# A change to a kernel

A Trainium2 kernel in Tile. Each change is traced through the code before it is run; then its result is given, and at the end why.

## The inputs

From the reference program:

~~~python
kernel_name = 'mk_seq_postln_d1_jaxref_r4_fa05a4'
~~~

The reference program's inputs, by name, type and shape:

~~~text
L0_attn_x: float32 [8, 1024, 256]
L0_attn_Wq: float32 [256, 256]
L0_attn_bq: float32 [256]
L0_attn_Wk: float32 [256, 256]
L0_attn_bk: float32 [256]
L0_attn_Wv: float32 [256, 256]
L0_attn_bv: float32 [256]
L0_attn_Wo: float32 [256, 256]
L0_attn_bo: float32 [256]
L0_ffn_router_w0: float32 [256, 32]
L0_ffn_wg0: float32 [32, 256, 128]
L0_ffn_wu0: float32 [32, 256, 128]
L0_ffn_wd0: float32 [32, 128, 256]
L0_ffn_router_w1: float32 [256, 32]
L0_ffn_wg1: float32 [32, 256, 128]
L0_ffn_wu1: float32 [32, 256, 128]
L0_ffn_wd1: float32 [32, 128, 256]
~~~

## The kernel

This version passes the check below. Parts that the changes do not touch are left out, as marked.

~~~python
from collections import defaultdict
from contextlib import ExitStack, nullcontext
import numpy as np
import concourse.bass as bass
import concourse.tile as tile
from concourse import mybir
from concourse.bass import ds, ts
from concourse.masks import make_identity
from concourse._compat import with_exitstack
F32 = mybir.dt.float32
F32R = mybir.dt.float32r
BF16 = mybir.dt.bfloat16
I32 = mybir.dt.int32
U32 = mybir.dt.uint32
AF = mybir.ActivationFunctionType
ALU = mybir.AluOpType
AX = mybir.AxisListType
P = 128
B, L, D = 8, 1024, 256
H, DH = 16, 16
E, HID, TOPK = 32, 128, 2
NG = H // 4
NTB = L // P
NT = B * NTB
NV = B * 2 * NG
CAP = B * L
BLK = 128
NBLK = B * L * TOPK // BLK + E
LEVELS = (2, 4, 6, 7, 8)
DONE = {b: (b * L * TOPK + E * (BLK - 1)) // BLK for b in LEVELS}
EARLY = ((B - 1) * L * TOPK - E * (BLK - 1)) // BLK
RUN = NBLK - E // 2
NOWHERE = 1 << 22
EPS = 1e-5
SPB = 2 * NG * NTB
NS = B * SPB
LEAD = 5
FIRST = 3
DMA = 4
MAX, TABLES, TAIL, MAKE, SCATTER, PARTS = range(6)
RATES = {"pe": (0.28, 0.7), "dve": (0.14, 0.8), "act": (0.2, 0.8), "pool": (1.25, 1.5)}
LAST_RATES = {**RATES, "dve": (0.28, 0.8)}
END_RATES = {"pe": (0.4, 0.7), "dve": (1.0, 1.0), "act": (0.3, 0.8), "pool": (1.25, 1.5)}
BLOCK_RATES = {"pe": (0.35, 0.7), "dve": (0.42, 0.8), "act": (0.4, 0.8), "pool": (0.31, 1.1)}
PINNED = True
KQ = 96
QPARTS = (0, 1, 2, 0, 1, 0)
KPARTS = (0, 0, 0, 1, 1, 2)
def bc(ap, axis, n):
    ap = ap.unsqueeze(axis)
    shape = list(ap.shape)
    shape[axis] = n
    return ap.to_broadcast(shape)
@with_exitstack
def postln_attn_moe_kernel(ctx: ExitStack, tc: tile.TileContext, x, xt, w, small, bo, wgu0, wd0, wgu1, wd1,
                           rope, out):
    nc = tc.nc
    PSUM = bass.MemoryType.PSUM
    const = ctx.enter_context(tc.tile_pool(name="const", bufs=1))
    dram = ctx.enter_context(tc.tile_pool(name="dram", bufs=1, space=bass.MemoryType.DRAM))
    xs = [dram.tile([E * CAP, D], F32, name=f"xs{g}") for g in range(2)]
    md = [dram.tile([E * CAP, 2], F32, name=f"md{g}") for g in range(2)]
    yk = [dram.tile([2 * B * L + NBLK * BLK, D], F32, name=f"yk{g}") for g in range(2)]
    yd = dram.tile([B * L, D], F32, name="yd")
    qd = [dram.tile([H, 2, 6, DH // 2, L], BF16, name=f"qd{i}") for i in range(2)]
    kd = [dram.tile([H, 2, 6, DH // 2, L], BF16, name=f"kd{i}") for i in range(2)]
    avd = [dram.tile([H, 32, L], F32, name=f"avd{i}") for i in range(2)]
    rzd = [dram.tile([P, 64], F32, name=f"rzd{i}") for i in range(2)]
    xv = x.rearrange("b l d -> (b l) d").rearrange("(t p) d -> p t d", p=P)
    ydv = yd.rearrange("(t p) d -> p t d", p=P)
    order = tc.keep_in_program_order
    def load(dst, src):
        return order(nc.sync.dma_start(dst, src))
    class InOrder:
        pinned = False
        def __init__(self, engine):
            self.engine, self.last = engine, {}
        def __getattr__(self, name):
            f = getattr(self.engine, name)
            def traced(*a, **k):
                i = f(*a, **k)
                self.last.pop("other", None)
                self.last["other"] = i.ins
                return order(i) if InOrder.pinned else i
            return traced
    pe, act, dve, gps = (InOrder(e) for e in (nc.tensor, nc.scalar, nc.vector, nc.gpsimd))
    def scatter_rows(kind, out, rows, src):
        last = [i for k, i in gps.last.items() if k != kind]
        with tc.issue_after(last[-1]) if last else nullcontext():
            ins = nc.gpsimd.indirect_dma_start(out=out[:, :], out_offset=bass.IndirectOffsetOnAxis(ap=rows, axis=0),
                                               in_=src, in_offset=None).ins
        gps.last.pop(kind, None)
        gps.last[kind] = ins
        return ins
    ident = const.tile([P, P], F32, name="ident")
    make_identity(nc, ident)
    epsc = const.tile([P, 1], F32, name="epsc")
    nc.vector.memset(epsc, EPS)
    iota_e = const.tile([P, E], F32, name="iota_e")
    nc.gpsimd.iota(iota_e, pattern=[[1, E]], base=0, channel_multiplier=0,
                   allow_small_or_imprecise_dtypes=True)
    iota_p = const.tile([P, 1], F32, name="iota_p")
    nc.gpsimd.iota(iota_p, pattern=[[1, 1]], base=0, channel_multiplier=1,
                   allow_small_or_imprecise_dtypes=True)
    count = const.tile([P, 2 * E], F32, name="count")
    nc.vector.memset(count, 0.0)
    make, attn, after, rest, final = (ExitStack() for _ in range(5))
    def pool(stack, name, bufs, side="left", **kw):
        return stack.enter_context(tc.tile_pool(name=name, bufs=bufs, side=side, **kw))
    t2, t4 = pool(rest, "t2", 3, "right"), pool(rest, "t4", 4, "right")
    t1, w4 = pool(after, "t1", 1, "right"), pool(after, "w4", 4, "right")
    a1, a2, a3 = (pool(attn, f"a{i}", i, "right") for i in (1, 2, 3))
    qs, ks, vt, free = [None] * 3, [None] * 3, [None] * 2, {}
    def ring(stack, i):
        r = pool(stack, f"ring{i}", 1, "right")
        qs[i] = r.tile([KQ + 3, 4, 512], BF16, name=f"qs{i}")
        ks[i] = r.tile([KQ + 3, 2, 4, 512], BF16, name=f"ks{i}")
    def values_of(stack, i):
        vt[i] = pool(stack, f"vt{i}", 1, "right").tile([P, NTB, H, DH + 1], F32, name=f"vt{i}")
# ... lines 120 to 123 left out
        free[step] = ExitStack()
        what(free[step], i)
    wpool = pool(make, "wpool", 1)
    cs = wpool.tile([P, 2, L], F32, name="cs")
    wqT, wkT = ([wpool.tile([P, 2, 2, P], F32R, name=f"w{n}T{i}") for i in range(2)] for n in "qk")
    wvT = [wpool.tile([P, 2, D], F32R, name=f"wvT{i}") for i in range(2)]
    bqc = wpool.tile([P, 2], F32, name="bqc")
    bkc = wpool.tile([P, 2], F32, name="bkc")
    zero = wpool.tile([P, D], F32, name="zero")
    nowhere = wpool.tile([P, E, 2], F32, name="nowhere")
    identb = a1.tile([P, P], BF16, name="identb")
    nc.vector.tensor_copy(identb, ident)
    woT = [t1.tile([P, 2, D], F32R, name=f"woT{i}") for i in range(2)]
    wr = t1.tile([P, 2, 2 * E], F32, name="wr")
    bob = t1.tile([P, D], F32, name="bob")
    iota_k = t1.tile([P, 2], F32, name="iota_k")
    nc.gpsimd.iota(iota_k, pattern=[[1, 2]], base=0, channel_multiplier=0,
                   allow_small_or_imprecise_dtypes=True)
    onesb = t1.tile([P, P], BF16, name="onesb")
    nc.vector.memset(onesb, 1.0)
    before = t1.tile([P, P], BF16, name="before")
# ... lines 145 to 147 left out
    iota_t = t1.tile([P, NT], F32, name="iota_t")
# ... lines 149 to 156 left out
    def ps2(name):
        return p2.tile([P, 2, 512], F32, tag="p2", name=name)
    def bank(name, dt=F32):
        return p1.tile([P, 512], dt, tag="p1", name=name)
    xin = {}
    def load_x(b, half):
        xin[b, half] = w4k.tile([P, 2, 512], F32, tag="xin", name=f"xin{b}_{half}")
        load(xin[b, half], xt[b, half])
    def split(hi, lo, src):
        nc.scalar.copy(hi, src)
        nc.vector.tensor_tensor(lo, src, hi, ALU.subtract)
    av = pa.tile([P, 512], F32, name="av")
    nc.vector.memset(av, 0.0)
    with tc.tile_pool(name="wload", bufs=1) as wl:
        wn = wl.tile([P, 4, 2, D], F32, name="wn")
# ... lines 172 to 174 left out
        sm = wl.tile([P, 6], F32, name="sm")
# ... lines 176 to 178 left out
        bo1 = wl.tile([P, D], F32, name="bo1")
# ... lines 180 to 185 left out
        for n, dst in enumerate((wkT, wqT, wvT, woT)):
            split(*(t if n >= 2 else t.rearrange("p c a m -> p c (a m)") for t in dst), wn[:, n])
        bvr = wl.tile([P, 2, P], F32, name="bvr")
# ... lines 189 to 191 left out
        ps = ps2("psbo")
# ... lines 193 to 203 left out
    def zeros(g, q):
        def first(a):
            return a.rearrange("(e n) d -> n e d", e=E)[0:P]
        load(first(xs[g])[:, ts(q, 8), :], bc(zero, 1, 8))
        if q == 0:
            load(first(md[g]), nowhere)
    xT, raw, pt = {}, {}, {}
    def products(out, lhs, rhs, part):
        steps = [(i, j, c) for i, j in ((0, 0), (0, 1), (1, 0)) for c in range(2)]
        for n, (i, j, c) in enumerate(steps):
            if n % part == 0:
                yield int(n > 0), dict(pe=0.64)
            pe.matmul(out, lhs(i, c), rhs(j, c), start=n == 0, stop=n == len(steps) - 1)
    def split_x(b, half, eng):
        x = xin.pop((b, half))
        hi, lo = xT[b, half] = [xp.tile([P, 2, 512], F32R, tag=f"xT{i}", name=f"xT{b}_{half}_{i}") for i in range(2)]
        for c in range(2):
            yield 1, dict(act=0.5)
            act.copy(hi[:, c, :], x[:, c, :])
        for c in range(2):
            yield 1, dict(pool=1.2)
            eng.tensor_tensor(lo[:, c, :], x[:, c, :], hi[:, c, :], ALU.subtract)
    def project_qk(b, op, half):
        r = raw[b, op, half] = rp.tile([P, 2, 512], F32, tag="raw", name=f"raw{b}_{op}_{half}")
        x = xT[b, half]
        w, bias = ((wqT, bqc), (wkT, bkc))[op]
        for a in range(2):
            yield 1, dict(bank=1)
            ps = bank(f"psqk{b}_{op}_{half}_{a}")
            yield from products(ps, lambda i, c: w[i][:, c, a, :], lambda j, c: x[j][:, c, :], 3)
            yield 0, dict(act=0.57, bank=-1)
            act.activation(r[:, a, :], ps, AF.Identity, bias=bias[:, a : a + 1])
    def project_v(b, half):
        x = xT[b, half]
        for t in (0, 2):
            yield 1, dict(bank=1)
            ps = bank(f"psv{b}_{half}_{t}").rearrange("p (t d) -> p t d", t=2)
            for k in range(2):
                yield k, {}
                yield from products(ps[:, k, :], lambda i, c: x[i][:, c, ts(t + k, P)], lambda j, c: wvT[j][:, c, :], 6)
            yield 0, dict(act=0.48, bank=-1)
            act.copy(vt[b % 2][:, ds(half * 4 + t, 2), :, 0:DH], ps.rearrange("p t (h i) -> p t h i", h=H))
    def rotate(b, op, half, eng):
        r = raw.pop((b, op, half))
        t = w4k.tile([P, 2, 512], F32, tag="rt", name=f"rt{b}_{op}_{half}")
        h, m, l = pt[b, op, half] = [ptp.tile([P, 2, 512], BF16, tag="pt", name=f"pt{b}_{op}_{half}_{i}")
                                     for i in range(3)]
        cos, sin = (cs[:, i, ts(half, 512)] for i in range(2))
        for dst, by in ((t, sin), (r, cos)):
# ... lines 253 to 259 left out
        for dst, a, b in ((m, r, h), (r, r, h), (l, r, m)):
            yield 0, dict(pool=2.1)
            eng.tensor_tensor(dst, a, b, ALU.subtract)
    def store_parts(b, op, half, heads=range(H)):
        src = pt[b, op, half]
        dst, parts = ((qd, QPARTS), (kd, KPARTS))[op]
        rows = ds(heads.start * 8, len(heads) * 8)
        for i in sorted(range(6), key=lambda i: parts[i]):
            load(dst[b % 2][heads.start : heads.stop, half, i], src[parts[i]][rows].rearrange("p a t -> p (a t)"))
    def unit(v):
        b, i = divmod(v, 2 * NG)
        return b, *divmod(i, NG)
    def load_stack(v, op):
        b, half, g = unit(v)
        src, dst = ((qd, qs[v % 3]), (kd, ks[v % 3]))[op]
        for i in range(2) if op else (half,):
            load(dst[0:KQ, i] if op else dst[0:KQ],
                 src[b % 2][ts(g, 4), i].rearrange("h b i (a t) -> (b i a) h t", a=2))
    negm = {}
    def max_tile(m):
        v, k = divmod(m, 2 * NTB)
        t, j = divmod(k, 4)
        if k == 0:
            negm[v] = a2.tile([P, 4, NTB // 2], F32, tag="negm", name=f"negm{v}")
        ps = ps2(f"psm{v}_{k}")
        for c in range(2):
            pe.matmul(ps[:, c, :], qs[v % 3][0:KQ, j, ts(t, P)],
                      ks[v % 3][0:KQ, c, j, :], start=True, stop=True)
        dve.tensor_reduce(negm[v][:, j, t : t + 1], ps.rearrange("p a n -> p (a n)"), AX.X,
                          ALU.max, negate=True)
    def finish_max(v):
        yield 0, {}
        n = negm.pop(v)
        p = a2.tile([P, 3, 4, NTB // 2], BF16, tag="negp", name=f"negp{v}")
# ... lines 294 to 301 left out
        ps = bank(f"psn{v}", BF16)[0:48, 0:P]
        pe.transpose(ps, p.rearrange("p s j t -> p (s j t)"), identb)
        yield 0, dict(act=0.16, bank=-1)
        nm = a2.tile([48, P], BF16, tag="nm", name=f"nm{v}")
# ... lines 306 to 308 left out
    def score(v, c, j, wide):
        if j == 0:
            es[v, c] = a3.tile([P, 4, 512], F32, tag="es", name=f"es{v}_{c}")
        if wide and j % 2:
            return
        n = 2 if wide else 1
        name = f"pss{v}_{c}_{j}"
        ps = ps2(name) if wide else bank(name).rearrange("p (n q) -> p n q", n=1)
        for i in range(n):
            pe.matmul(ps[:, i, :], ks[v % 3][:, c // 4, j + i, ts(c % 4, P)], qs[v % 3][:, j + i, :], start=True, stop=True)
        act.activation(es[v, c][:, j : j + n, :], ps, AF.Exp, scale=DH ** -0.5)
    def values(v, c):
        b, half, g = unit(v)
        e = es.pop((v, c))
        for j in range(4):
            pe.matmul(av[ds(32 * j, DH + 1), :], vt[b % 2][:, c, 4 * g + j, :], e[:, j, :],
                      start=(c == 0), stop=(c == NTB - 1))
    def keep_values(v, c):
        b, half, g = unit(v)
        if c == NTB - 1:
            ev = a2.tile([P, 512], F32, tag="ev", name=f"ev{v}")
            act.copy(ev, av)
            left["act"] = min(left["act"] - 0.48, 0)
            load(avd[b % 2][ts(g, 4), :, ts(half, 512)], ev)
# ... lines 333 to 337 left out
        eng.tensor_single_scalar(t.bitcast(I32), v.bitcast(I32), 1, op=ALU.logical_shift_right)
# ... lines 339 to 350 left out
    NH = NTB // 2
    S = 2 * NH
    def tail(b, half):
        nm = f"{b}_{half}"
        tiles = ds(b * NTB + half * NH, NH)
        def small(pool, shape, tag, dt=F32):
            return pool.tile(shape, dt, tag=tag, name=f"{tag}{nm}")
        side, on = (gps, "pool") if b < B - 1 else (dve, "dve")
        def cost(us):
            return {on: us * (2 if on == "pool" else 1)}
        copy, cp = (act.copy, "act") if b < B - 1 else (dve.tensor_copy, "dve")
        yield 0, {}
        src = avd[b % 2][:, :, ts(half, 512)]
# ... lines 364 to 368 left out
        last = (b, half) == (B - 1, 1)
        keep = pool(final, "t2b", 1) if last else t2
        rows = small(keep, [P, NH, D], "rows")
# ... lines 372 to 391 left out
        st = small(t1, [P, NH, 6], "bst")
# ... lines 393 to 478 left out
        ps = bank(f"psk{nm}")
# ... lines 480 to 498 left out
        if last:
            flow(SCATTER, 2 * (NS + 1 + EARLY), scatter(b, rows, mt, spos, (1,)))
    def scatter(b, rows, mt, spos, groups):
        yield 1, {}
        for g in groups:
            for dst, name in ((xs, "rows"), (md, "meta")):
                for t in range(NH):
                    for k in range(2):
                        yield (t == 0 and k == 0), dict(pool=1.04)
                        i = (t * 2 + g) * 2 + k
                        sca = scatter_rows("rows", dst[g], spos[:, i : i + 1],
                                           rows[:, t, :] if dst is xs else mt[:, t, g, k, :])
                        tc.declare_no_dep(sca, group=f"{name}{g}", reason="each row has a slot of its own")
                        tc.add_to_no_dep_group(f"{name}{g}", sca)
                        if b == B - 1 and g == 0:
                            tc.declare_no_dep(sca, group="early", reason="these blocks were full before")
                            tc.add_to_no_dep_group("late", sca)
    E2 = 2 * E
    upto, same = (t1.tile([E2, E2], F32, name=n) for n in ("upto", "same"))
    grp = t1.tile([E2, 2, P], F32, name="grp")
    iota_b, ind, pos = (t1.tile([E2, NBLK], F32, name=n) for n in ("iota_b", "ind", "pos"))
    base_e, up = (t1.tile([E2, 1], F32, name=n) for n in ("base_e", "up"))
    nc.gpsimd.memset(upto, 1.0)
    nc.gpsimd.affine_select(out=upto, in_=upto, compare_op=ALU.is_ge, fill=0.0, base=0,
                            pattern=[[1, E2]], channel_multiplier=-1)
    nc.gpsimd.memset(upto[0:E, E:E2], 0.0)
    nc.gpsimd.memset(grp, 0.0)
    nc.gpsimd.memset(same, 0.0)
    for g in range(2):
        nc.gpsimd.memset(grp[ts(g, E), g, :], 1.0)
        nc.gpsimd.memset(same[ts(g, E), ts(g, E)], 1.0)
    nc.gpsimd.iota(iota_b, pattern=[[1, NBLK]], base=0, channel_multiplier=0,
                   allow_small_or_imprecise_dtypes=True)
    nc.gpsimd.iota(base_e, pattern=[[1, 1]], base=0, channel_multiplier=CAP,
                   allow_small_or_imprecise_dtypes=True)
    nc.vector.tensor_scalar_add(base_e[E:E2], base_e[E:E2], float(-E * CAP))
    nc.vector.memset(up[0:E], 0.0)
    nc.vector.memset(up[E:E2], float(BLK - 1))
    table, used = {}, []
    def numbers(nm, what, src, n, row, dst):
        yield 1, dict(pe=0.5, bank=1)
        ps = bank(f"pst{nm}{what}")[:, 0 : 2 * NBLK].rearrange("p (g n) -> p g n", g=2)
        for g in range(len(dst)):
            pe.matmul(ps[:, g, 0:n], grp[:, g, :], src[:, 0:n], start=True, stop=True)
        yield 0, dict(dve=0.5, bank=-1)
        for g, (d, i) in enumerate(dst):
            dve.tensor_scalar(d, ps[row, g, i:n], *{"e": (1.0 / CAP, 0.0), "r": (1.0, 0.0), "o": (1.0, float(BLK))}[what],
                              op0=ALU.mult, op1=ALU.add)
    def tables(level):
        last = level == len(LEVELS) - 1
        cols = t1.tile([E2, 8], F32, tag="cols", name=f"cols{level}")
        cnt, nb, ends, first, off, lim = (cols[:, i : i + 1] for i in range(6))
        nbi = t1.tile([E2, 1], I32, tag="nbi", name=f"nbi{level}")
        upto_now = t1.tile([E2, 1], F32, tag=f"used{level % 2}", name=f"used{level}")
        t, i, p = (t1.tile([E2, NBLK], F32, tag=f"r{i}", name=f"r{level}_{i}") for i in range(3))
        if level == 0:
            i, p = ind, pos
        yield 0, dict(dve=0.5)
        dve.tensor_tensor(t[:, 0:E2], count[0:E2], ident[0:E2, 0:E2], ALU.mult)
        dve.tensor_reduce(cnt, t[:, 0:E2], AX.X, ALU.add)
        yield 0, dict(dve=0.4)
        if last:
            dve.tensor_scalar_add(nbi, cnt, float(BLK - 1))
        else:
            dve.tensor_tensor(nbi, cnt, up, ALU.add)
        dve.tensor_single_scalar(nbi, nbi, BLK.bit_length() - 1, op=ALU.logical_shift_right)
        yield 0, dict(dve=0.3)
        dve.tensor_copy(upto_now, nbi)
        if used:
            dve.tensor_tensor(nb, upto_now, used[-1], ALU.subtract)
        yield 1, dict(pe=0.1, bank=1)
        ps = bank(f"pse{level}")[0:E2, 0:1]
        pe.matmul(ps, upto, nb if used else upto_now, start=True, stop=not used)
        if used:
            pe.matmul(ps, same, used[-1], start=False, stop=True)
        yield 0, dict(dve=0.4, bank=-1)
        dve.tensor_copy(ends, ps)
# ... lines 576 to 578 left out
        yield 0, dict(dve=0.6)
        dve.tensor_scalar(t, iota_b, ends, None, op0=ALU.is_ge)
        dve.tensor_scalar(p, iota_b, off if used else first, float(BLK), op0=ALU.subtract, op1=ALU.mult)
        yield 0, dict(dve=0.6)
# ... lines 583 to 595 left out
        if last:
# ... lines 597 to 604 left out
            dve.tensor_tensor(t, i, t, ALU.add)
            def places(tab, row):
                return [(tab[row, EARLY:NBLK], EARLY), (tab[row, NBLK : 2 * NBLK], 0)]
            for what, src, tab, row in (("e", i, table["br"], slice(0, 1)), ("r", t, table["br"], slice(32, 33)),
# ... lines 609 to 611 left out
            dve.tensor_copy(table["run"], table["o"][0:1, RUN : 2 * NBLK : NBLK])
    todo = defaultdict(list)
    def at(step, task):
        todo[step].append(task)
    flows, now = [], [-1 << 20]
    left = defaultdict(float, bank=1)
    def flow(priority, slot, gen):
        f = [priority, slot, {}, gen]
        flows.append(f)
        flows.sort(key=lambda f: f[0])
        advance(f, max(slot, now[0]))
    def advance(f, slot):
        try:
            gap, f[2] = next(f[3])
            f[1] = slot + gap
        except StopIteration:
            flows[:] = [i for i in flows if i is not f]
    def run(slot, rates):
        now[0] = slot
        for e, (rate, most) in rates.items():
            left[e] = min(left[e] + rate, most)
        while True:
            for f in list(flows):
                need = f[2]
                if need.get("bank", 0) > 0 and f[0] > MAX and flows[0][0] == MAX:
                    continue
                if f[1] <= slot and all(left[e] > 0 for e, t in need.items() if t > 0 and (f[0] > MAX or e == "bank")):
                    for e, t in need.items():
                        left[e] -= t
                    for e in ("dve", "act"):
                        left[e] += need.get("pe", 0)
                    advance(f, slot)
                    break
            else:
                return
    def make_parts(b, op, half):
        yield from rotate(b, op, half, gps)
        yield DMA // 2, {}
        store_parts(b, op, half)
        if (b, op, half) == (B - 1, 0, 1):
            make.close()
    def make_qkv(b):
        for half in range(2):
            yield from split_x(b, half, gps)
            yield 2, {}
        for op, half in ((1, 0), (1, 1), (0, 0), (0, 1)):
            yield from project_qk(b, op, half)
            flow(PARTS, 0, make_parts(b, op, half))
            if op == 0:
                yield from project_v(b, half)
# ... lines 662 to 677 left out
    def through(gen):
        for _ in gen:
            pass
# ... lines 681 to 696 left out
    for i in range(8):
        g, q = divmod(i, 4)
        at(8 * i, lambda g=g, q=q: zeros(g, q))
    weights = ((wgu0, wd0), (wgu1, wd1))
    wts = [[None, None], [None, None]]
    def open_weights(stack, g, i, side):
        shape, n = (([P, E, 2, 2, HID], 2), ([P, E, D], 4))[i]
        t = wts[g][i] = pool(stack, f"we{g}_{i}", 1, side).tile(shape, F32, name=f"we{g}_{i}")
        if i == 0:
            t = t.rearrange("p e i j f -> p e (i j f)")
        return [lambda q=q: load(t[:, ts(q, n)], weights[g][i][:, ts(q, n)]) for q in range(E // n)]
    mp, ex = {}, [ExitStack() for _ in range(2)]
    def open_tables():
        kp = pool(ctx, "kp", 1)
        table["far"] = kp.tile([P, 1], F32, name="far")
        nc.gpsimd.memset(table["far"], float(NOWHERE))
        table["br"] = kp.tile([33, 2 * NBLK], I32, name="br")
        table["run"] = kp.tile([1, 2], I32, name="run")
        table["o"] = kp.tile([P, 2 * NBLK], BF16, name="tab")
    def open_experts():
        for n in (2, 3, 4, 9):
            mp[n] = pool(ctx, f"m{n}", n)
        for i, part in enumerate(open_weights(ex[0], 0, 0, "left")):
            at(NS - 2 * SPB // NG + 2 + i, part)
    def open_down():
        for i, part in enumerate(open_weights(ex[0], 0, 1, "left")):
            at(NS - NTB + 2 + i // 2, part)
    at(SPB * (B - 1) + 1, open_tables)
    at(NS - 2 * SPB // NG + 1, open_experts)
    at(NS - NTB + 1, open_down)
    def tasks(step):
        for task in todo.pop(step, []):
            task()
    for step in sorted(todo):
        if step < -NTB - LEAD:
            tasks(step)
    for step in range(-NTB - LEAD, NS + 1):
        m = 2 * (step + NTB + LEAD)
        more = m < 2 * NTB * NV
        v, c = divmod(step, NTB)
        live = 0 <= step < NS
        InOrder.pinned = PINNED
        rates = END_RATES if not more else RATES if step < SPB * (B - 1) else LAST_RATES
        tasks(step)
        if live:
            assert c or v not in negm
            score(v, c, 0, not more)
        if more:
            max_tile(m)
        if live:
            score(v, c, 1, not more)
        if step >= 1:
            values(*divmod(step - 1, NTB))
        run(2 * step, rates)
        if live:
            score(v, c, 2, not more)
        if more:
            max_tile(m + 1)
        if step >= 1:
            keep_values(*divmod(step - 1, NTB))
        if live:
            score(v, c, 3, not more)
        run(2 * step + 1, rates)
    InOrder.pinned = False
    attn.close()
    st, expert, row0 = {}, {}, {}
    xload = []
    AHEAD = 4
    m2, m3, m4, m9 = (mp[n] for n in (2, 3, 4, 9))
    def registers(engine, row, g, n, top, into, after):
        with tc.issue_after(after) if after is not None else nullcontext():
            _, v = nc.values_load_multi_w_load_instructions(
                table["br"][row : row + 1, ds(g * NBLK + n, AHEAD)], engines=[engine], min_val=0, max_val=top,
                skip_runtime_bounds_check_because="the table holds no others")
        for i in range(AHEAD):
            into[g, n + i] = v[i]
    def fetch(g, n):
        if n % AHEAD == 0:
            registers(mybir.EngineType.SP, 32, g, n, E * CAP - BLK, row0, xload[-1] if xload and n != RUN else None)
        r0 = row0.pop((g, n))
        xb = m4.tile([P, D], F32, tag="xb", name=f"xb{g}_{n}")
        mb = m9.tile([P, 2], F32, tag="mb", name=f"mb{g}_{n}")
        for dst, src in ((xb, xs), (mb, md)):
            ld = load(dst, src[g][ds(r0, BLK), :])
            if g == 0 and n < EARLY:
                tc.declare_no_dep(ld.ins, group="late", reason="these blocks were full before")
                tc.add_to_no_dep_group("early", ld.ins)
        xload.append(ld.ins)
        st[g, n] = [xb, mb]
    def turn(g, n):
        xb, mb = st[g, n]
        ps = banks("px", f"px{g}_{n}")[:, 0 : 2 * BLK].rearrange("p (j n) -> p j n", j=2)
        for j in range(2):
            order(nc.tensor.transpose(ps[:, j, :], xb[:, j:D:2], ident))
        xbT = m2.tile([P, 2, BLK], F32, tag="xbT", name=f"xbT{g}_{n}")
        order(nc.vector.tensor_copy(xbT, ps))
        i = g * NBLK + n
        to = m9.tile([P, 1], I32, tag="to", name=f"to{g}_{n}")
        if g == 0 and n < EARLY:
            order(nc.vector.tensor_copy(to, mb[:, 0:1]))
        else:
            a = m2.tile([P, 1], F32, tag="a", name=f"a{g}_{n}")
            order(nc.vector.scalar_tensor_tensor(a, iota_p, table["o"][:, i : i + 1], table["far"],
                                                 op0=ALU.is_lt, op1=ALU.mult))
            order(nc.vector.tensor_tensor(a, a, mb[:, 0:1], ALU.add))
            order(nc.vector.scalar_tensor_tensor(to, iota_p, float(2 * B * L + n * BLK), a, op0=ALU.add, op1=ALU.min))
        st[g, n] = [xbT, mb, to]
    def up(g, n):
        xbT = st[g, n][0]
        wgu = wts[g][0]
        if n in (0, RUN):
            registers(mybir.EngineType.PE, 0, g, n, E - 1, expert, None)
        e = expert[g, n]
        pgu = banks("pg", f"pgu{g}_{n}")
        for j in range(2):
            mm = order(nc.tensor.matmul(pgu[:, 0 : 2 * HID], xbT[:, j, :],
                                        wgu[:, ds(e, 1), :, j, :].rearrange("p e i f -> p (e i) f"),
                                        start=(j == 0), stop=(j == 1)))
        if n % AHEAD == AHEAD - 1 and n + 1 not in (RUN, NBLK):
            registers(mybir.EngineType.PE, 0, g, n + 1, E - 1, expert, mm.ins)
        h = m2.tile([P, HID], F32, tag="h", name=f"h{g}_{n}")
        order(nc.scalar.activation(h, pgu[:, 0:HID], AF.Silu))
        order(nc.vector.tensor_tensor(h, h, pgu[:, HID : 2 * HID], ALU.mult))
        st[g, n].append(h)
    def turn_h(g, n):
        h = st[g, n][3]
        ps = banks("ph", f"ph{g}_{n}")[:, 0:BLK]
        order(nc.tensor.transpose(ps, h, ident))
        hT = m2.tile([P, BLK], F32, tag="hT", name=f"hT{g}_{n}")
        order(nc.scalar.copy(hT, ps))
        st[g, n].append(hT)
    def down(g, n):
        _, mb, to, _, hT = st.pop((g, n))
        e = expert.pop((g, n))
        pyt = banks("py", f"py{g}_{n}")[:, 0:D]
        order(nc.tensor.matmul(pyt, hT, wts[g][1][:, ds(e, 1), :].rearrange("p e f -> p (e f)"), start=True,
                               stop=True))
        yb = m3.tile([P, D], F32, tag="yb", name=f"yb{g}_{n}")
        order(nc.scalar.activation(yb, pyt, AF.Copy, scale=mb[:, 1:2]))
        sca = scatter_rows("results", yk[g], to[:, 0:1], yb)
        tc.declare_no_dep(sca, group=f"yk{g}", reason="each row has a slot of its own")
        tc.add_to_no_dep_group(f"yk{g}", sca)
        for b in LEVELS[:-1] if g else ():
            if n >= DONE[b]:
                tc.declare_no_dep(sca, group=f"read{b}", reason="these tokens' rows are all of the blocks before")
                tc.add_to_no_dep_group(f"behind{b}", sca)
    BEFORE = 16
    def behind_run(g):
        return nc.values_load(table["run"][:, g : g + 1], min_val=0, max_val=BLK,
                              skip_runtime_bounds_check_because="a number of a block's rows")
    def group(g, between):
        def blocks(start, stop, between=lambda n: None):
            for n in range(start, stop + 7):
                for lag, stage in ((0, fetch), (5, up), (3, turn), (6, turn_h), (7, down)):
                    if start <= n - lag < stop:
                        stage(g, n - lag)
                between(n)
        more = []
        def also(n):
            if n == RUN - BEFORE:
                more.append(behind_run(g))
            between(n)
        blocks(0, RUN, also)
        with tc.If(more[0] < BLK):
            gps.last.clear()
            blocks(RUN, NBLK)
        gps.last.clear()
        xload.clear()
    one, own = ExitStack(), {}
    ring5 = pool(one, "ring", 5, space=PSUM)
    def banks(tag, name):
        if own:
            return own[tag].tile([P, 512], F32, tag=tag, name=name)
        return ring5.tile([P, 512], F32, tag="ring", name=name)
    parts = []
    def between(n):
        tasks(NS + 1 + n)
        for k in range(2):
            run(2 * (NS + n + 1) + k, BLOCK_RATES)
        if n == EARLY - 2:
            while len(flows) > 1:
                run(now[0] + 1, BLOCK_RATES)
        if n == EARLY:
            one.close()
            after.close()
            rest.close()
            for tag in ("px", "pg", "ph", "py"):
                own[tag] = pool(ctx, tag, 2, space=PSUM)
            parts.extend(open_weights(ex[1], 1, 0, "right"))
        if n > EARLY and not flows and wts[1][1] is None:
            final.close()
            parts.extend(open_weights(ex[1], 1, 1, "right"))
        if parts and n % 2:
            parts.pop(0)()
    group(0, between)
    ex[0].close()
    fp = ctx.enter_context(tc.tile_pool(name="fp", bufs=1))
    f3 = ctx.enter_context(tc.tile_pool(name="f3", bufs=6))
    f4 = ctx.enter_context(tc.tile_pool(name="f4", bufs=4))
    acc = fp.tile([P, NT, D], F32, name="acc")
    ov = out.rearrange("b l d -> (b l) d").rearrange("(t p) d -> p t d", p=P)
    CT = 2
    NF = NT // CT
    EVERY = 2.7
    LATE = NF // 2
    part = {}
    def rows_in(g, i, pool):
        if g == 0:
            load(acc[:, ts(i, CT), :], ydv[:, ts(i, CT), :])
        r = part[g, i] = pool.tile([P, CT, 2, D], F32, tag="r", name=f"r{g}_{i}")
        ld = load(r.rearrange("p t k d -> p t (k d)"),
                  yk[g][0 : 2 * B * L].rearrange("(t p k) d -> p t (k d)", p=P, k=2)[:, ts(i, CT), :])
        b = next(b for b in LEVELS if i * CT < b * NTB)
        if g and b < B:
            tc.declare_no_dep(ld.ins, group=f"behind{b}", reason="these tokens' rows are all of the blocks before")
            tc.add_to_no_dep_group(f"read{b}", ld.ins)
    def group_rows(i):
        return acc[:, ts(i, CT), :]
    def finish(i0, n):
        t0 = i0 * CT
        n *= CT
        mv = f4.tile([P, n, 2], F32, tag="mv", name=f"mvf{i0}")
        st = f4.tile([P, n, 6], F32, tag="bst", name=f"bstf{i0}")
# ... lines 920 to 925 left out
        v, r, t, nb = (f4.tile([P, n], F32, tag=f"is{k}", name=f"isf{i0}_{k}") for k in range(4))
# ... lines 927 to 932 left out
    def store(i):
        yield 0, {}
        load(ov[:, ts(i, CT), :], group_rows(i))
    S1 = now[0] + 16
    def pair(g, i, eng):
        r = part[g, i]
        paired.append((g, i))
        yield 0, dict(dve=0.6) if eng is dve else dict(pool=1.2)
        eng.tensor_tensor(r[:, :, 0, :], r[:, :, 0, :], r[:, :, 1, :], ALU.add)
    def add(g, i):
        yield 0, dict(dve=0.6)
        rows = group_rows(i)
        dve.tensor_tensor(rows, rows, part.pop((g, i))[:, :, 0, :], ALU.add)
        if g and i < LATE and i % 4 == 3:
            flow(TAIL, 0, finish(i - 3, 4))
# ... lines 948 to 952 left out
    behind = [(g, i) for n, g, i in seq if n > RUN + 5]
    paired = []
    def combine():
        for k, (n, g, i) in enumerate(seq):
            if (g, i) in behind:
                return
            yield max(0, S1 + n - now[0]), {}
            rows_in(g, i, f3)
            if k >= 2:
                yield from pair(*seq[k - 2][1:], gps)
            if k >= 3:
                yield from add(*seq[k - 3][1:])
    GROUP_RATES = {"dve": (0.75, 1.0), "act": (0.8, 1.0), "pool": (0.6, 1.3)}
    flow(MAKE, S1, combine())
    InOrder.pinned = True
    def between(n):
        run(S1 + n, GROUP_RATES)
    group(1, between)
    ex[1].close()
    fr = ctx.enter_context(tc.tile_pool(name="fr", bufs=NF - LATE))
    for g, i in behind:
        rows_in(g, i, fr)
    late = {}
    def moments(i):
        rows = group_rows(i)
        mv = late[i] = fr.tile([P, CT, 2], F32, tag="mv", name=f"mvl{i}")
        st = fr.tile([P, CT, 6], F32, tag="bst", name=f"bstl{i}")
        for j in range(CT):
            dve.bn_stats(st[:, j, :], rows[:, j, :])
        for j in range(CT):
            dve.bn_aggr(mv[:, j, :], st[:, j, :])
        act.activation(mv[:, :, 1], mv[:, :, 1], AF.Sqrt, bias=epsc)
    def norm(i):
        rows, mv = group_rows(i), late.pop(i)
        nb = fr.tile([P, CT], F32, tag="nb", name=f"nbl{i}")
        dve.reciprocal(mv[:, :, 1], mv[:, :, 1])
        dve.scalar_tensor_tensor(nb, mv[:, :, 0], -1.0, mv[:, :, 1], op0=ALU.mult, op1=ALU.mult)
        for j in range(CT):
            act.activation(rows[:, j, :], rows[:, j, :], AF.Identity, bias=nb[:, j : j + 1], scale=mv[:, j, 1:2])
# ... lines 992 to 1004 left out
def rope_table():
    inv = np.float32(1.0) / np.float32(10000.0) ** (np.arange(0, DH, 2, dtype=np.float32) / np.float32(DH))
    freqs = np.outer(inv, np.arange(L, dtype=np.float32))
    rows = np.stack([np.cos(freqs), np.sin(freqs)], axis=1).astype(np.float32)
    return np.ascontiguousarray(np.tile(rows, (H, 1, 1)))
def kernel_arrays(inputs):
    def a(name):
        return np.asarray(inputs["L0_" + name])
    def columns(v):
        return v.reshape(H, 2, DH // 2).transpose(0, 2, 1).reshape(P, 2)
# ... lines 1015 to 1033 left out
def kernel(**inputs):
    import concourse.bacc as _bacc
    from concourse.bass_utils import run_bass_kernel_spmd as _run
    nc = _bacc.Bacc("TRN2", target_bir_lowering=False, num_devices=1)
    arrays = kernel_arrays(inputs)
    args = [nc.dram_tensor(name, a.shape, mybir.dt.from_np(a.dtype), kind="ExternalInput").ap()
            for name, a in arrays.items()]
    args.append(nc.dram_tensor("out_0_dram", (B, L, D), F32, kind="ExternalOutput").ap())
    with tile.TileContext(nc) as tc:
        postln_attn_moe_kernel(tc, *args)
    r = _run(nc, [arrays], core_ids=[0])
    return r.results[0]["out_0_dram"]
~~~

## The check

Each version is built for the chip and then run in the instruction-level simulator with its race detector on. The run must end, and the outputs must be finite and agree with the reference within bounds. A version can fail by a data race, a semaphore race, a deadlock, NaN or inf, wrong values, a read of memory that it has not written, or a refusal by the build. The simulator fills memory that was never written with NaN and refuses most reads of bytes that still belong to an earlier tile. Tile gives a tile its slot at its first write; tiles of one tag take their slots in the order in which the code first writes them, while other ready work may be reordered; a deadlock over slots is found when the kernel is built.

## Change 1, to the kernel above

~~~diff
--- before.py
+++ after.py
@@ -517,7 +517,7 @@
     upto, same = (t1.tile([E2, E2], F32, name=n) for n in ("upto", "same"))
     grp = t1.tile([E2, 2, P], F32, name="grp")
     iota_b, ind, pos = (t1.tile([E2, NBLK], F32, name=n) for n in ("iota_b", "ind", "pos"))
-    base_e, up = (t1.tile([E2, 1], F32, name=n) for n in ("base_e", "up"))
+    base_e, round_up = (t1.tile([E2, 1], F32, name=n) for n in ("base_e", "round_up"))
     nc.gpsimd.memset(upto, 1.0)
     nc.gpsimd.affine_select(out=upto, in_=upto, compare_op=ALU.is_ge, fill=0.0, base=0,
                             pattern=[[1, E2]], channel_multiplier=-1)
@@ -532,8 +532,8 @@
     nc.gpsimd.iota(base_e, pattern=[[1, 1]], base=0, channel_multiplier=CAP,
                    allow_small_or_imprecise_dtypes=True)
     nc.vector.tensor_scalar_add(base_e[E:E2], base_e[E:E2], float(-E * CAP))
-    nc.vector.memset(up[0:E], 0.0)
-    nc.vector.memset(up[E:E2], float(BLK - 1))
+    nc.vector.memset(round_up[0:E], 0.0)
+    nc.vector.memset(round_up[E:E2], float(BLK - 1))
     table, used = {}, []
     def numbers(nm, what, src, n, row, dst):
         yield 1, dict(pe=0.5, bank=1)
@@ -560,7 +560,7 @@
         if last:
             dve.tensor_scalar_add(nbi, cnt, float(BLK - 1))
         else:
-            dve.tensor_tensor(nbi, cnt, up, ALU.add)
+            dve.tensor_tensor(nbi, cnt, round_up, ALU.add)
         dve.tensor_single_scalar(nbi, nbi, BLK.bit_length() - 1, op=ALU.logical_shift_right)
         yield 0, dict(dve=0.3)
         dve.tensor_copy(upto_now, nbi)
@@ -706,6 +706,112 @@
             t = t.rearrange("p e i j f -> p e (i j f)")
         return [lambda q=q: load(t[:, ts(q, n)], weights[g][i][:, ts(q, n)]) for q in range(E // n)]
     mp, ex = {}, [ExitStack() for _ in range(2)]
+    st, expert, row0 = {}, {}, {}
+    xload = []
+    AHEAD = 4
+    def registers(engine, row, g, n, top, into, after):
+        with tc.issue_after(after) if after is not None else nullcontext():
+            _, v = nc.values_load_multi_w_load_instructions(
+                table["br"][row : row + 1, ds(g * NBLK + n, AHEAD)], engines=[engine], min_val=0, max_val=top,
+                skip_runtime_bounds_check_because="the table holds no others")
+        for i in range(AHEAD):
+            into[g, n + i] = v[i]
+    def fetch(g, n):
+        if (g, n) in st:
+            return
+        if n % AHEAD == 0:
+            registers(mybir.EngineType.SP, 32, g, n, E * CAP - BLK, row0, xload[-1] if xload and n != RUN else None)
+        r0 = row0.pop((g, n))
+        xb = mp[4].tile([P, D], F32, tag="xb", name=f"xb{g}_{n}")
+        mb = mp[9].tile([P, 2], F32, tag="mb", name=f"mb{g}_{n}")
+        for dst, src in ((xb, xs), (mb, md)):
+            ld = load(dst, src[g][ds(r0, BLK), :])
+            if g == 0 and n < EARLY:
+                tc.declare_no_dep(ld.ins, group="late", reason="these blocks were full before")
+                tc.add_to_no_dep_group("early", ld.ins)
+        xload.append(ld.ins)
+        st[g, n] = [xb, mb]
+    def turn(g, n):
+        xb, mb = st[g, n]
+        ps = banks("px", f"px{g}_{n}")[:, 0 : 2 * BLK].rearrange("p (j n) -> p j n", j=2)
+        for j in range(2):
+            order(nc.tensor.transpose(ps[:, j, :], xb[:, j:D:2], ident))
+        xbT = mp[2].tile([P, 2, BLK], F32, tag="xbT", name=f"xbT{g}_{n}")
+        order(nc.vector.tensor_copy(xbT, ps))
+        i = g * NBLK + n
+        to = mp[9].tile([P, 1], I32, tag="to", name=f"to{g}_{n}")
+        if g == 0 and n < EARLY:
+            order(nc.vector.tensor_copy(to, mb[:, 0:1]))
+        else:
+            a = mp[2].tile([P, 1], F32, tag="a", name=f"a{g}_{n}")
+            order(nc.vector.scalar_tensor_tensor(a, iota_p, table["o"][:, i : i + 1], table["far"],
+                                                 op0=ALU.is_lt, op1=ALU.mult))
+            order(nc.vector.tensor_tensor(a, a, mb[:, 0:1], ALU.add))
+            order(nc.vector.scalar_tensor_tensor(to, iota_p, float(2 * B * L + n * BLK), a, op0=ALU.add, op1=ALU.min))
+        st[g, n] = [xbT, mb, to]
+    def up(g, n):
+        xbT = st[g, n][0]
+        wgu = wts[g][0]
+        if n in (0, RUN):
+            registers(mybir.EngineType.PE, 0, g, n, E - 1, expert, None)
+        e = expert[g, n]
+        pgu = banks("pg", f"pgu{g}_{n}")
+        for j in range(2):
+            mm = order(nc.tensor.matmul(pgu[:, 0 : 2 * HID], xbT[:, j, :],
+                                        wgu[:, ds(e, 1), :, j, :].rearrange("p e i f -> p (e i) f"),
+                                        start=(j == 0), stop=(j == 1)))
+        if n % AHEAD == AHEAD - 1 and n + 1 not in (RUN, NBLK):
+            registers(mybir.EngineType.PE, 0, g, n + 1, E - 1, expert, mm.ins)
+        h = mp[2].tile([P, HID], F32, tag="h", name=f"h{g}_{n}")
+        order(nc.scalar.activation(h, pgu[:, 0:HID], AF.Silu))
+        order(nc.vector.tensor_tensor(h, h, pgu[:, HID : 2 * HID], ALU.mult))
+        st[g, n].append(h)
+    def turn_h(g, n):
+        h = st[g, n][3]
+        ps = banks("ph", f"ph{g}_{n}")[:, 0:BLK]
+        order(nc.tensor.transpose(ps, h, ident))
+        hT = mp[2].tile([P, BLK], F32, tag="hT", name=f"hT{g}_{n}")
+        order(nc.scalar.copy(hT, ps))
+        st[g, n].append(hT)
+    def down(g, n):
+        _, mb, to, _, hT = st.pop((g, n))
+        e = expert.pop((g, n))
+        pyt = banks("py", f"py{g}_{n}")[:, 0:D]
+        order(nc.tensor.matmul(pyt, hT, wts[g][1][:, ds(e, 1), :].rearrange("p e f -> p (e f)"), start=True,
+                               stop=True))
+        yb = mp[3].tile([P, D], F32, tag="yb", name=f"yb{g}_{n}")
+        order(nc.scalar.activation(yb, pyt, AF.Copy, scale=mb[:, 1:2]))
+        sca = scatter_rows("results", yk[g], to[:, 0:1], yb)
+        tc.declare_no_dep(sca, group=f"yk{g}", reason="each row has a slot of its own")
+        tc.add_to_no_dep_group(f"yk{g}", sca)
+        for b in LEVELS[:-1] if g else ():
+            if n >= DONE[b]:
+                tc.declare_no_dep(sca, group=f"read{b}", reason="these tokens' rows are all of the blocks before")
+                tc.add_to_no_dep_group(f"behind{b}", sca)
+    BEFORE = 16
+    def behind_run(g):
+        return nc.values_load(table["run"][:, g : g + 1], min_val=0, max_val=BLK,
+                              skip_runtime_bounds_check_because="a number of a block's rows")
+    def group(g, between):
+        def blocks(start, stop, between=lambda n: None):
+            for n in range(start, stop + 7):
+                for lag, stage in ((0, fetch), (5, up), (3, turn), (6, turn_h), (7, down)):
+                    if start <= n - lag < stop:
+                        stage(g, n - lag)
+                between(n)
+        more = []
+        def also(n):
+            if n == RUN - BEFORE:
+                more.append(behind_run(g))
+            between(n)
+        blocks(0, RUN, also)
+        for n in range(0):
+            fetch(1, n)
+        with tc.If(more[0] < BLK):
+            gps.last.clear()
+            blocks(RUN, NBLK)
+        gps.last.clear()
+        xload.clear()
     def open_tables():
         kp = pool(ctx, "kp", 1)
         table["far"] = kp.tile([P, 1], F32, name="far")
@@ -724,6 +830,7 @@
     at(SPB * (B - 1) + 1, open_tables)
     at(NS - 2 * SPB // NG + 1, open_experts)
     at(NS - NTB + 1, open_down)
+    at(NS - 2, lambda: [fetch(0, n) for n in range(3)])
     def tasks(step):
         for task in todo.pop(step, []):
             task()
@@ -759,109 +866,6 @@
         run(2 * step + 1, rates)
     InOrder.pinned = False
     attn.close()
-    st, expert, row0 = {}, {}, {}
-    xload = []
-    AHEAD = 4
-    m2, m3, m4, m9 = (mp[n] for n in (2, 3, 4, 9))
-    def registers(engine, row, g, n, top, into, after):
-        with tc.issue_after(after) if after is not None else nullcontext():
-            _, v = nc.values_load_multi_w_load_instructions(
-                table["br"][row : row + 1, ds(g * NBLK + n, AHEAD)], engines=[engine], min_val=0, max_val=top,
-                skip_runtime_bounds_check_because="the table holds no others")
-        for i in range(AHEAD):
-            into[g, n + i] = v[i]
-    def fetch(g, n):
-        if n % AHEAD == 0:
-            registers(mybir.EngineType.SP, 32, g, n, E * CAP - BLK, row0, xload[-1] if xload and n != RUN else None)
-        r0 = row0.pop((g, n))
-        xb = m4.tile([P, D], F32, tag="xb", name=f"xb{g}_{n}")
-        mb = m9.tile([P, 2], F32, tag="mb", name=f"mb{g}_{n}")
-        for dst, src in ((xb, xs), (mb, md)):
-            ld = load(dst, src[g][ds(r0, BLK), :])
-            if g == 0 and n < EARLY:
-                tc.declare_no_dep(ld.ins, group="late", reason="these blocks were full before")
-                tc.add_to_no_dep_group("early", ld.ins)
-        xload.append(ld.ins)
-        st[g, n] = [xb, mb]
-    def turn(g, n):
-        xb, mb = st[g, n]
-        ps = banks("px", f"px{g}_{n}")[:, 0 : 2 * BLK].rearrange("p (j n) -> p j n", j=2)
-        for j in range(2):
-            order(nc.tensor.transpose(ps[:, j, :], xb[:, j:D:2], ident))
-        xbT = m2.tile([P, 2, BLK], F32, tag="xbT", name=f"xbT{g}_{n}")
-        order(nc.vector.tensor_copy(xbT, ps))
-        i = g * NBLK + n
-        to = m9.tile([P, 1], I32, tag="to", name=f"to{g}_{n}")
-        if g == 0 and n < EARLY:
-            order(nc.vector.tensor_copy(to, mb[:, 0:1]))
-        else:
-            a = m2.tile([P, 1], F32, tag="a", name=f"a{g}_{n}")
-            order(nc.vector.scalar_tensor_tensor(a, iota_p, table["o"][:, i : i + 1], table["far"],
-                                                 op0=ALU.is_lt, op1=ALU.mult))
-            order(nc.vector.tensor_tensor(a, a, mb[:, 0:1], ALU.add))
-            order(nc.vector.scalar_tensor_tensor(to, iota_p, float(2 * B * L + n * BLK), a, op0=ALU.add, op1=ALU.min))
-        st[g, n] = [xbT, mb, to]
-    def up(g, n):
-        xbT = st[g, n][0]
-        wgu = wts[g][0]
-        if n in (0, RUN):
-            registers(mybir.EngineType.PE, 0, g, n, E - 1, expert, None)
-        e = expert[g, n]
-        pgu = banks("pg", f"pgu{g}_{n}")
-        for j in range(2):
-            mm = order(nc.tensor.matmul(pgu[:, 0 : 2 * HID], xbT[:, j, :],
-                                        wgu[:, ds(e, 1), :, j, :].rearrange("p e i f -> p (e i) f"),
-                                        start=(j == 0), stop=(j == 1)))
-        if n % AHEAD == AHEAD - 1 and n + 1 not in (RUN, NBLK):
-            registers(mybir.EngineType.PE, 0, g, n + 1, E - 1, expert, mm.ins)
-        h = m2.tile([P, HID], F32, tag="h", name=f"h{g}_{n}")
-        order(nc.scalar.activation(h, pgu[:, 0:HID], AF.Silu))
-        order(nc.vector.tensor_tensor(h, h, pgu[:, HID : 2 * HID], ALU.mult))
-        st[g, n].append(h)
-    def turn_h(g, n):
-        h = st[g, n][3]
-        ps = banks("ph", f"ph{g}_{n}")[:, 0:BLK]
-        order(nc.tensor.transpose(ps, h, ident))
-        hT = m2.tile([P, BLK], F32, tag="hT", name=f"hT{g}_{n}")
-        order(nc.scalar.copy(hT, ps))
-        st[g, n].append(hT)
-    def down(g, n):
-        _, mb, to, _, hT = st.pop((g, n))
-        e = expert.pop((g, n))
-        pyt = banks("py", f"py{g}_{n}")[:, 0:D]
-        order(nc.tensor.matmul(pyt, hT, wts[g][1][:, ds(e, 1), :].rearrange("p e f -> p (e f)"), start=True,
-                               stop=True))
-        yb = m3.tile([P, D], F32, tag="yb", name=f"yb{g}_{n}")
-        order(nc.scalar.activation(yb, pyt, AF.Copy, scale=mb[:, 1:2]))
-        sca = scatter_rows("results", yk[g], to[:, 0:1], yb)
-        tc.declare_no_dep(sca, group=f"yk{g}", reason="each row has a slot of its own")
-        tc.add_to_no_dep_group(f"yk{g}", sca)
-        for b in LEVELS[:-1] if g else ():
-            if n >= DONE[b]:
-                tc.declare_no_dep(sca, group=f"read{b}", reason="these tokens' rows are all of the blocks before")
-                tc.add_to_no_dep_group(f"behind{b}", sca)
-    BEFORE = 16
-    def behind_run(g):
-        return nc.values_load(table["run"][:, g : g + 1], min_val=0, max_val=BLK,
-                              skip_runtime_bounds_check_because="a number of a block's rows")
-    def group(g, between):
-        def blocks(start, stop, between=lambda n: None):
-            for n in range(start, stop + 7):
-                for lag, stage in ((0, fetch), (5, up), (3, turn), (6, turn_h), (7, down)):
-                    if start <= n - lag < stop:
-                        stage(g, n - lag)
-                between(n)
-        more = []
-        def also(n):
-            if n == RUN - BEFORE:
-                more.append(behind_run(g))
-            between(n)
-        blocks(0, RUN, also)
-        with tc.If(more[0] < BLK):
-            gps.last.clear()
-            blocks(RUN, NBLK)
-        gps.last.clear()
-        xload.clear()
     one, own = ExitStack(), {}
     ring5 = pool(one, "ring", 5, space=PSUM)
     def banks(tag, name):
~~~

### Trace

1. The diff, hunk by hunk.
 - Tile `up` ([E2, 1] in `t1`) becomes `round_up`: its allocation, two memsets, and one read in `tables`.
 - `st`, `expert`, `row0`, `xload`, `AHEAD` and the functions `registers` through `group` move above `open_tables`. `m2`, `m3`, `m4`, `m9` become `mp[2]`, `mp[3]`, `mp[4]`, `mp[9]`.
 - `fetch` gains `if (g, n) in st: return`. `group` gains `for n in range(0): fetch(1, n)`, which runs no trip.
 - `at(NS - 2, lambda: [fetch(0, n) for n in range(3)])` adds an earlier issue of blocks 0, 1, 2 of group 0. It touches tags `xb`, `mb`, DRAM `xs[0]`, `md[0]`, and `table["br"]` row 32.
 - The old definitions are deleted.

2. The rename. `def up(g, n)` now binds before the step loop, while `tables` runs inside it. Would a level below the last read a function as a tile? `dve.tensor_tensor(nbi, cnt, round_up, ALU.add)` reads the new name. Its bytes come from `nc.vector.memset(round_up[0:E], 0.0)` and `nc.vector.memset(round_up[E:E2], float(BLK - 1))`, partitions 0..31 and 32..63, all 64 covered. Lines 576-578, 583-595 and 597-604 of `tables` are partly left out, and nothing is taken from them here.

3. Other names. `st` in `tail`, `finish` and `moments` is assigned inside each function, so it is local and cannot disturb the dictionary. `banks` and `own` are bound after the step loop, but only `turn`, `up`, `turn_h` and `down` call `banks`, and those run from `group`, called later. `fetch` needs `mp`, `table`, `xs`, `md`, `load`, `registers`, `row0`, `xload`, all bound by step NS - 2. `group` keeps calling the function `up`.

4. Numbers. SPB = 2*4*8 = 64, NS = 512, NBLK = 16384/128 + 32 = 160, RUN = 144, EARLY = (14336 - 4064)//128 = 80. The new task runs at step 510. `open_tables` runs at 449. `open_experts` runs at 512 - 128//4 + 1 = 481, so `mp[4]` and `mp[9]` exist. Its 16 weight parts are issued at 482..497. `open_down` runs at 505, with its 8 parts at 506..509. The task at 510 comes after all of these, so no weight load is queued behind the new loads.

5. Slots. Trips n = 0, 1, 2 take three `xb` tiles of 4 and three `mb` tiles of 9. No pool grows. In `group(0, between)`, `blocks(0, RUN, also)` calls `fetch(0, 0)`, (0, 1), (0, 2); each returns at once because `st` holds the key until `down` pops it. `fetch(0, 3)` takes the fourth `xb`, with the register found in `row0`, since `into[g, n + i]` filled 0..3 at n = 0. `turn(0, 0)` runs at n = 3, after that fetch. At n = 4 the fifth `xb` waits for the transpose of block 0, issued one trip before. The middle trip n = 76 and later ones are as before. First-write order of `xb` and `mb` stays 0, 1, 2, 3, so slots rotate as before.

6. Skips elsewhere. Blocks 144..159 lie inside `tc.If`; none is in `st`, so each fetch loads inside. Group 1 uses keys (1, n), which no earlier fetch created. At n = 4, `xload[-1]` is the `mb` load of block 3, as before. `xload.clear()` still ends each group.

7. The register load at 510 reads `table["br"][32:33, 0:4]`. Who writes those columns? The last level writes `[(tab[row, EARLY:NBLK], EARLY), (tab[row, NBLK : 2 * NBLK], 0)]`, columns 80 on. Columns 0..79 therefore come from an earlier level, in part of `tables` left out. The levels are 2, 4, 6, 7 batches, and the bound EARLY is computed from B - 1 = 7 batches, so the level for 7 is the latest candidate. Is it traced before step 510? Batch 6 ends its attention at step 448, leaving about 62 steps, 124 slots. At `LAST_RATES` dve 0.28 that is about 34 us of DVE budget, while the printed table steps cost a few us, and TABLES ranks above TAIL and SCATTER. The start of the flow itself is left out, so this closes as likely rather than proven.

8. The rows. The fetch of blocks 0..2 must follow, in program order, the scatters that fill those blocks; only batch 7's group-0 scatters carry `group="early"`. One half of scatter is 2 groups * 2 targets * 4 tiles * 2 = 32 DMAs, 33.3 us of pool budget. At 1.25 per slot it takes 27 slots, under 14 steps. Batch 6's second half becomes ready some time after 448, and 124 slots give 155 us. Batch 7's first half cannot start its tail before about step 480, and flows of one priority keep their order under the stable sort. The issue point moves from after step 512 to 510, a loss of about three steps out of some sixty.

9. Batch 7. Its group-0 scatters may fall before or after the new loads. Those before are excused by `tc.declare_no_dep(ld.ins, group="late", ...)`; those after by `tc.declare_no_dep(sca, group="early", ...)`, and n = 0..2 satisfies `n < EARLY`. The bytes are disjoint by the meaning of EARLY: batch 7 rows take later slots than rows of blocks already full. That holds irrespective of when the load is issued.

10. Queue order on SP. `load` pins its DMAs in program order, so loads of steps 511 and 512, such as `load(avd[b % 2]...)`, stand behind the new ones. Can the fetch wait for something that waits for them? Its inputs are `br`, the scatters of batches up to 6, the zero fill, and fresh slots, all traced earlier. Batch 7's tail needs the later `avd` traffic, but the fetch does not depend on batch 7's scatters. No cycle appears. The register instruction also sits on SP with `after` None and waits only on `br`.

11. Completion. The Trainium skill's page "DMA: Bandwidth & Descriptors" says that neither the same queue nor the same engine orders two DMAs; the completion semaphore does. The scatters of batches up to 6 into `xs[0]` and `md[0]` keep their tracked dependency to the loads, since the no-dep groups exclude only batch 7. The loads therefore wait for completion and not merely for issue.

12. Pool lifetimes. `attn.close()` follows the loop and frees right-side pools; `mp` pools belong to `ctx`, so the prefetched tiles live on. `after`, `rest` and `one` close at n == EARLY in `between`, as before. PSUM is untouched at step 510, since `fetch` uses no bank.

13. Weighing. Renaming, slots, skips and queue order close on printed lines. The riskiest new access is the read of `br` and of `xs[0]` three steps earlier. It closes on `if g == 0 and n < EARLY:` for batch 7 and on the pool and DVE budgets for batch 6. If the early table were still pending at 510, the fault would be unwritten or stale data (G or F); the margin makes that unlikely. The forecast is a pass.

Verdict before the run: it passes the check (chance of passing: 86 in 100).

### Result

The version passed the check.

## Why change 1 passed

A near version deadlocked:

~~~text
DeadlockException: Deadlock detected!
Tile xb0_144_25172 (needed by I-25162, BassTileConditionalBlock from kernel.py::810) is waiting for a slot of tag 'xb' of pool 'm5' (bufs=5); only 2 of that tag's slots are held (by xb1_0_25154, xb1_1_25158), but this control-flow block can't start until as many are free as its body uses.
If the tiles on a line above must be live at the same time, raise bufs= for their tag or give some of them another tag.
  line 1047, in kernel: with tile.TileContext(nc) as tc:
~~~

From that version to this one:

~~~diff
--- before.py
+++ after.py
@@ -723,5 +723,5 @@
             registers(mybir.EngineType.SP, 32, g, n, E * CAP - BLK, row0, xload[-1] if xload and n != RUN else None)
         r0 = row0.pop((g, n))
-        xb = mp[5].tile([P, D], F32, tag="xb", name=f"xb{g}_{n}")
+        xb = mp[4].tile([P, D], F32, tag="xb", name=f"xb{g}_{n}")
         mb = mp[9].tile([P, 2], F32, tag="mb", name=f"mb{g}_{n}")
         for dst, src in ((xb, xs), (mb, md)):
@@ -806,5 +806,5 @@
             between(n)
         blocks(0, RUN, also)
-        for n in range(AHEAD - 2 if g == 0 else 0):
+        for n in range(0):
             fetch(1, n)
         with tc.If(more[0] < BLK):
@@ -812,6 +812,5 @@
             blocks(RUN, NBLK)
         gps.last.clear()
-        if g:
-            xload.clear()
+        xload.clear()
     def open_tables():
         kp = pool(ctx, "kp", 1)
@@ -822,5 +821,5 @@
         table["o"] = kp.tile([P, 2 * NBLK], BF16, name="tab")
     def open_experts():
-        for n in (2, 3, 5, 9):
+        for n in (2, 3, 4, 9):
             mp[n] = pool(ctx, f"m{n}", n)
         for i, part in enumerate(open_weights(ex[0], 0, 0, "left")):
~~~

The easiest place to break is a tile fetched before `tc.If` and freed only after it. The rule is in the message: a control-flow block "can't start until as many are free as its body uses". In the near version `for n in range(AHEAD - 2 if g == 0 else 0): fetch(1, n)` gave `xb1_0` and `xb1_1` slots before group 0's `with tc.If(more[0] < BLK):`. Their reader, `turn(1, n)`, is traced only in `group(1, between)`, after that block. The body's `blocks(RUN, NBLK)`, starting with the named tile `xb0_144`, wanted slots that those two held. Each side waited for the other.

Here `for n in range(0):` fetches nothing, so no `xb` crosses the block. The new early fetch crosses none either: blocks 0, 1, 2 are issued at step 510 and turned at n = 3, 4, 5 of `blocks(0, RUN, also)`, before the conditional. `if (g, n) in st: return` stops a second load. Going from 5 to 4 slots is not the cure; the two held tiles would remain (not run).

The rename to `round_up` also matters: `tables` reads that name during the step loop, when `up` is already the function.

On a chip. No chip run of this version is shown, and a pass in the simulator leaves that open.

The trace in hindsight. The forecast was right. Step 5 decided the slots of the early fetch, and step 1 saw that `range(0)` "runs no trip". No step asked what a tile held across `tc.If` would do, which is where the near version failed.

Step 7 is false in "At `LAST_RATES` dve 0.28 that is about 34 us": `more` ends at step 499, where `END_RATES` gives dve 1.0. Steps 448 to 498 grant 28.6 us and steps 499 to 509 grant 22, about 50 us before the caps, so the margin was larger.

Steps 7 and 8 rested on left-out lines for when the table and the batch 6 scatters start. The pass settles for this run that the table columns and the rows read at step 510 were in time; it does not show that every batch 6 scatter was.

To carry over: when a fetch is moved ahead of a Tile conditional block and its tiles are read only after that block, check each tag it fills: where the block's body uses at least as many tiles of that tag as the tag has slots, as here, the block can't start while a fetched tile holds one.
